# Masked cross-attention block with layer norms, residuals and frequency-domain feed-forward

A Trainium2 kernel in raw Bass, and a series of changes to it. Each change is traced through the code, then its result is given.

The kernel works on 16 chunks of 256 rows, each split into four slots of four heads, and every engine walks the same slot index v from `V0` to `V1` in its own unrolled loop. `plan` lists the fills: transposes, projections and feed-forward products that the tensor engine writes into the PSUM banks `G`; the scalar engine drains some of them with `hi`, and the vector engine drains every one with `lo`. Scores go to the banks `A`, are multiplied by the mask into `zs`, exponentiated, transposed through `PB`, and weighted with the values in `CX`. Pool does the layer-norm arithmetic, the softmax biases, the spread reciprocals and the low halves of the context. Ordering between engines comes from counting semaphores such as `g_done`, `g_hi`, `g_free`, `p_nb` and `p_rz`.

## The inputs

The reference program's inputs, by name, type and shape:

~~~text
x: float32 [2, 2048, 512]
ctx_1024: float32 [2, 128, 512]
mask_Bx1xSxS2_fk0: float32 [2, 1, 2048, 128]
L0_xattn_wq_w: float32 [512, 512]
L0_xattn_wq_b: float32 [512]
L0_xattn_wk_w: float32 [512, 512]
L0_xattn_wk_b: float32 [512]
L0_xattn_wv_w: float32 [512, 512]
L0_xattn_wv_b: float32 [512]
L0_xattn_wo_w: float32 [512, 512]
L0_xattn_wo_b: float32 [512]
L0_ffn_w_freq_real: float32 [512, 512]
L0_ffn_w_freq_imag: float32 [512, 512]
L0_ffn_bias: float32 [512]
~~~

## The kernel

This version passes the check below.

~~~python
from contextlib import ExitStack
import concourse.bass as bass
from concourse import mybir
ALU = mybir.AluOpType
ACT = mybir.ActivationFunctionType
AX = mybir.AxisListType
F32 = mybir.dt.float32
F32R = mybir.dt.float32r
F16 = mybir.dt.float16
D = 512
NB = 2
S = 2048
KEYS = 128
CH = 256
NC = NB * S // CH
NS = 4 * NC
V0, V1 = -13, NS + 15
NEG = 1e9
MASK_SCALE = 1e-9 / 32.0 ** 0.5
EPS = 1e-5
NX = 6
NM = 3
NZ = 3
NO = 4
def plan():
    fills, slots = [], {}
    early = {
        -10: [("CT", 0), ("CT", 1)],
        -9: [("K", 0)],
        -8: [("K", 1)],
        -7: [("V", 0), ("V", 1)],
        -3: [("U", 0)], -2: [("U", 1)], -1: [("U", 2)], 0: [("U", 3)],
        3: [("M", 0)], 4: [("M", 1)], 5: [("M", 2)], 6: [("M", 3)],
    }
    for v in range(V0, V1):
        c, r = divmod(v, 4)
        g = {
            0: [("Q", c + 1, 1), ("WO", c - 2, 0), ("XT", c + 2, 0)],
            1: [("WO", c - 2, 1), ("XT", c + 2, 1)],
            2: [("Q", c + 2, 0), ("T2", c - 2, 0), ("FF", c - 3, 1)],
            3: [("T2", c - 2, 1), ("FF", c - 2, 0)],
        }[r]
        g = [f for f in g if 0 <= f[1] < NC] + early.get(v, [])
        base = len(fills)
        fills += g
        gs = [("G", base + i) for i in range(len(g))]
        items = gs[:1]
        if 0 <= v - 2 < NS:
            items += [("PT", v - 2, 0), ("PT", v - 2, 1)]
        if 0 <= v + 1 < NS:
            items += [("S", v + 1, 0), ("S", v + 1, 1)]
        items += gs[1:2]
        if 0 <= v - 3 < NS:
            items += [("PV", v - 3)]
        items += gs[2:]
        slots[v] = (items, [base + i for i in range(len(g))])
    return fills, slots
def build(nc, x, ctx_in, mask, wq, bq, wk, bk, wv, bv, wo, bo, lparts, tables, bf, eye, out):
    fills, slots = plan()
    at = {f: n for n, f in enumerate(fills)}
    with ExitStack() as stack:
        def sem(name):
            return stack.enter_context(nc.semaphore(name))
        base = 16512
        top = nc.sbuf_usable_end
        stack.enter_context(nc.sbuf_tensor("arena", [128, (top - base) // 4 - 16], F32))
        pos = [base]
        def sb(name, shape, dt, where=None):
            n = 2 if dt == F16 else 4
            for s in shape[1:]:
                n *= s
            n = (n + 31) // 32 * 32
            a = pos[0] if where is None else where
            if where is None:
                pos[0] += n
            assert a + n <= top, (name, a + n, top)
            return nc.alloc_sbuf_tensor_at(name, shape, dt, offset=a), a
        xs, _ = sb("xs", [128, NX, 2, D], F32)
        xn, _ = sb("xn", [128, 2, D], F32)
        xth, _ = sb("xth", [128, 4, CH], F32R)
        xtl, _ = sb("xtl", [128, 4, CH], F32R)
        wqh, _ = sb("wqh", [128, 4, D], F32R)
        wql, _ = sb("wql", [128, 4, D], F32R)
        woh, _ = sb("woh", [128, 4, D], F32R)
        wol, _ = sb("wol", [128, 4, D], F32R)
        mh, _ = sb("mh", [128, 4, D], F32R)
        ml, _ = sb("ml", [128, 4, D], F32R)
        qh, _ = sb("qh", [128, 4, CH], F16)
        ql, _ = sb("ql", [128, 4, CH], F16)
        qs0, _ = sb("qs0", [128, 4, 4, CH], F16)
        qs1, a_qs1 = sb("qs1", [128, 4, 4, CH], F16)
        qs = [qs0, qs1]
        ks, _ = sb("ks", [128, 4, 4, NB, KEYS], F16)
        vs, _ = sb("vs", [128, NB, D], F32)
        ones, _ = sb("ones", [128, 128], F32)
        ident, _ = sb("ident", [128, 128], F32)
        ms, _ = sb("ms", [128, NM, 2, KEYS], F32)
        zs, a_zs = sb("zs", [128, NZ, 2, 4, KEYS], F32)
        pt, a_pt = sb("pt", [128, 2, 4, CH], F32)
        rec, _ = sb("rec", [128, 2, CH], F32)
        ch, a_ch = sb("ch", [128, 2, 4, CH], F32R)
        cl, _ = sb("cl", [128, 2, 4, CH], F32R)
        x1, _ = sb("x1", [128, NO, D], F32)
        x1n, _ = sb("x1n", [128, 2, D], F32)
        rzb, _ = sb("rzb", [128, 2, 8, 32], F32)
        cn, _ = sb("cn", [128, 2, CH], F32)
        x1h, a_x1h = sb("x1h", [128, 2, 4, 128], F32R)
        x1l, _ = sb("x1l", [128, 2, 4, 128], F32R)
        bob, _ = sb("bob", [128, D], F32)
        bfb, _ = sb("bfb", [128, D], F32)
        bqc, _ = sb("bqc", [128, 4], F32)
        bkc, _ = sb("bkc", [128, 4], F32)
        bvr, _ = sb("bvr", [1, D], F32)
        half, _ = sb("half", [128, 2], F32)
        st1, _ = sb("st1", [128, 2, 6], F32)
        ag1, _ = sb("ag1", [128, 2, 2, 2], F32)
        sm1, _ = sb("sm1", [128, 2, 3, 2], F32)
        st2, _ = sb("st2", [128, 2, 6], F32)
        ag2, _ = sb("ag2", [128, 2, 2], F32)
        sm2, _ = sb("sm2", [128, 2, 4], F32)
        nmin, _ = sb("nmin", [128, 4, 8], F32)
        nbias, _ = sb("nbias", [128, 4, 8], F32)
        zsum, _ = sb("zsum", [128, 4, 8], F32)
        rz, _ = sb("rz", [128, 4, 8], F32)
        us, a_us = sb("us", [128, 4, D], F32)
        wvs, a_wv = sb("wvs", [128, 4, D], F32)
        wks, _ = sb("wks", [128, 4, D], F32, a_zs)
        cxs, _ = sb("cxs", [128, NB, D], F32, a_zs + 8192)
        cxt, _ = sb("cxt", [128, NB, 4, KEYS], F32, a_pt)
        kh, _ = sb("kh", [128, 4, NB, KEYS], F16, a_qs1)
        kl, _ = sb("kl", [128, 4, NB, KEYS], F16, a_qs1 + 2048)
        lp, _ = sb("lp", [128, 16, 512], F32, a_ch)
        assert a_ch + 32768 == a_x1h
        tb, _ = sb("tb", [128, 4, D], F32, a_x1h)
        wqs, _ = sb("wqs", [128, 4, D], F32, a_us)
        wos, _ = sb("wos", [128, 4, D], F32, a_wv)
        bank = [stack.enter_context(nc.psum_tensor(f"bank{i}", [128, 512], F32)) for i in range(8)]
        A, PB, CX, G = bank[0:3], bank[3:5], bank[5], bank[6:8]
        d_x = [sem(f"d_x{i}") for i in range(NX)]
        d_m = [sem(f"d_m{i}") for i in range(NM)]
        d_q = [sem(f"d_q{i}") for i in range(2)]
        d_o = [sem(f"d_o{i}") for i in range(NO)]
        d_eye, d_cx, d_wq, d_wk, d_wv, d_wo = (sem(f"d_{n}") for n in ("eye", "cx", "wq", "wk", "wv", "wo"))
        d_b, d_lp, d_tb, d_ks = (sem(f"d_{n}") for n in ("b", "lp", "tb", "ks"))
        g_done, sc_done, pt_done, pv_done = (sem(n) for n in ("g_done", "sc_done", "pt_done", "pv_done"))
        g_hi, ex_done, pt_copied, ch_done = (sem(n) for n in ("g_hi", "ex_done", "pt_copied", "ch_done"))
        w_hi, rc_done = sem("w_hi"), sem("rc_done")
        g_free, tt_done, eq_done, mn_done = (sem(n) for n in ("g_free", "tt_done", "eq_done", "mn_done"))
        rz_done, cn_done, s1_done, a1_done, s2_done, a2_done, w_lo = (
            sem(n) for n in ("rz_done", "cn_done", "s1_done", "a1_done", "s2_done", "a2_done", "w_lo"))
        p_const, p_ms, p_nb, p_cl, p_n1, p_xb, p_n2, p_x1b, p_sm, p_l, p_rz = (
            sem(n) for n in ("p_const", "p_ms", "p_nb", "p_cl", "p_n1", "p_xb", "p_n2", "p_x1b", "p_sm", "p_l", "p_rz"))
        hi_count = {}
        for n, f in enumerate(fills):
            if f[0] in ("XT", "Q", "T2", "M", "K"):
                hi_count[n] = len(hi_count) + 1
        def tile_of(c, t):
            return 2 * c + t
        x_d = x.rearrange("b (c t p) d -> p (b c) t d", t=2, p=128)
        m_d = mask.rearrange("b o (c t p) k -> p (b o c) t k", t=2, p=128)
        o_d = out.rearrange("b (n p) d -> p (b n) d", p=128)
        def w_view(w):
            return w.rearrange("(k p) n -> p k n", p=128)
        block = stack.enter_context(nc.Block())
        @block.sync
        def _(sp):
            def load_x(c):
                if c >= NX:
                    sp.wait_ge(g_free, at["WO", c - NX, 1] + 1)
                sp.dma_start(xs[:, c % NX], x_d[:, c]).then_inc(d_x[c % NX], 16)
            def load_mask(c):
                if c >= NM:
                    sp.wait_ge(tt_done, 2 * (4 * (c - NM) + 3) + 2)
                sp.dma_start(ms[:, c % NM], m_d[:, c]).then_inc(d_m[c % NM], 16)
            def stack_q(c):
                sp.wait_ge(g_free, at["Q", c, 1] + 1)
                if c == 1:
                    sp.wait_ge(d_ks, 12 * 16)
                if c >= 2:
                    sp.wait_ge(sc_done, 2 * (4 * (c - 2) + 3) + 2)
                for j in range(4):
                    for k, src in enumerate((qh, ql, qh)):
                        sp.dma_start(qs[c % 2][32 * k:32 * k + 32, :, j, :],
                                     src[32 * j:32 * j + 32, :, :]).then_inc(d_q[c % 2], 16)
            def store(c, t):
                n = tile_of(c, t)
                sp.wait_ge(g_free, at["FF", c, t] + 1)
                sp.dma_start(o_d[:, n], x1[:, n % NO, :]).then_inc(d_o[n % NO], 16)
            load_x(0)
            sp.dma_start(ident[:], eye).then_inc(d_eye, 16)
            sp.dma_start(cxs[:], ctx_in.rearrange("b k d -> k b d")).then_inc(d_cx, 16)
            sp.dma_start(wks[:], w_view(wk)).then_inc(d_wk, 16)
            sp.dma_start(wqs[:], w_view(wq)).then_inc(d_wq, 16)
            sp.dma_start(bqc[:], bq).then_inc(d_b, 16)
            sp.dma_start(bkc[:], bk).then_inc(d_b, 16)
            sp.dma_start(bvr[:], bv.rearrange("(o n) -> o n", o=1)).then_inc(d_b, 16)
            sp.dma_start(bob[:], bo.rearrange("(o n) -> o n", o=1).broadcast_to([128, D])).then_inc(d_b, 16)
            sp.dma_start(bfb[:], bf.rearrange("(o n) -> o n", o=1).broadcast_to([128, D])).then_inc(d_b, 16)
            sp.dma_start(wvs[:], w_view(wv)).then_inc(d_wv, 16)
            load_x(1)
            load_mask(0)
            for i in range(4):
                sp.dma_start(lp[:, 4 * i:4 * i + 4, :], lparts[:, 4 * i:4 * i + 4, :]).then_inc(d_lp, 16)
            sp.dma_start(tb[:], tables).then_inc(d_tb, 16)
            load_x(2)
            sp.wait_ge(g_free, at["K", 1] + 1)
            for j in range(4):
                for k, src in enumerate((kh, kh, kl)):
                    sp.dma_start(ks[32 * k:32 * k + 32, :, j, :, :].rearrange("p g b k -> p g (b k)"),
                                 src[32 * j:32 * j + 32].rearrange("p g b k -> p g (b k)")).then_inc(d_ks, 16)
            sp.wait_ge(g_done, at["V", 1] + 1)
            sp.dma_start(wos[:], w_view(wo)).then_inc(d_wo, 16)
            for v in range(V0, V1):
                c, r = divmod(v, 4)
                if r == 1 and 0 <= c + 1 < NC:
                    stack_q(c + 1)
                if r == 2 and 3 <= c + 4 < NC:
                    load_x(c + 4)
                if r == 0 and 1 <= c + 1 < NC:
                    load_mask(c + 1)
                if r == 0 and 0 <= c - 3 < NC:
                    store(c - 3, 0)
                if r == 3 and 0 <= c - 3 < NC:
                    store(c - 3, 1)
            for i in range(NO):
                sp.wait_ge(d_o[i], 16 * len(range(i, 2 * NC, NO)))
        @block.tensor
        def _(pe):
            def split_mm(o, pairs):
                mm = []
                for (h, l), (m, n) in pairs:
                    mm += [(h, m), (h, n), (l, m)]
                for i, (a, b) in enumerate(mm):
                    last = pe.matmul(o, a, b, start=(i == 0), stop=(i == len(mm) - 1))
                return last
            def full_mm(o, pairs):
                for i, (a, b) in enumerate(pairs):
                    last = pe.matmul(o, a, b, start=(i == 0), stop=(i == len(pairs) - 1))
                return last
            def fill(n):
                kind, c, *rest = fills[n]
                f = rest[0] if rest else 0
                o = G[n % 2]
                if n >= 2:
                    pe.wait_ge(g_free, n - 1)
                if kind == "CT":
                    if c == 0:
                        pe.wait_ge(d_eye, 16)
                        pe.wait_ge(d_cx, 16)
                    for k in range(4):
                        last = pe.transpose(o[:, 128 * k:128 * k + 128], cxs[:, c, 128 * k:128 * k + 128], ident[:])
                elif kind == "K":
                    pe.wait_ge(d_wk, 16)
                    pe.wait_ge(g_free, at["CT", 1] + 1)
                    for i in range(2):
                        g = 2 * c + i
                        last = full_mm(o[:, 256 * i:256 * i + 256],
                                       [(wks[:, k, 128 * g:128 * g + 128], cxt[:, :, k, :]) for k in range(4)])
                elif kind == "V":
                    pe.wait_ge(d_wv, 16)
                    pe.wait_ge(d_b, 5 * 16)
                    pe.wait_ge(p_const, 1)
                    last = full_mm(o[:], [(cxt[:, c, k, :], wvs[:, k, :]) for k in range(4)]
                                   + [(ones[0:1, :], bvr[:])])
                elif kind == "U":
                    pe.wait_ge(p_l, 12)
                    pe.wait_ge(d_tb, 16)
                    u, dt = divmod(c, 2)
                    pairs = []
                    for part in range(2):
                        for k in range(2):
                            lhs = lp[:, 4 * (2 * u + part), 256 * k + 128 * dt:256 * k + 128 * dt + 128]
                            pairs.append((lhs, tb[:, 2 * part + k, :]))
                    last = full_mm(o[:], pairs)
                elif kind == "M":
                    pe.wait_ge(g_free, at["U", 3] + 1)
                    last = full_mm(o[:], [(us[:, k, 128 * c:128 * c + 128], tb[:, k, :]) for k in range(4)])
                elif kind == "XT":
                    pe.wait_ge(p_n1, 2 * c + 2)
                    for i in range(2):
                        for t in range(2):
                            a = 256 * i + 128 * t
                            k = 2 * f + i
                            last = pe.transpose(o[:, a:a + 128], xn[:, t, 128 * k:128 * k + 128], ident[:])
                elif kind == "Q":
                    pe.wait_ge(w_lo, 1)
                    pe.wait_ge(g_free, at["XT", c, 1] + 1)
                    for i in range(2):
                        g = slice(128 * (2 * f + i), 128 * (2 * f + i) + 128)
                        last = split_mm(o[:, 256 * i:256 * i + 256],
                                        [((wqh[:, k, g], wql[:, k, g]), (xth[:, k, :], xtl[:, k, :]))
                                         for k in range(4)])
                elif kind == "WO":
                    pe.wait_ge(w_lo, 2)
                    pe.wait_ge(ch_done, 4 * c + 4)
                    pe.wait_ge(p_cl, 4 * c + 4)
                    g = slice(128 * f, 128 * f + 128)
                    last = split_mm(o[:], [((ch[:, c % 2, k, g], cl[:, c % 2, k, g]), (woh[:, k, :], wol[:, k, :]))
                                           for k in range(4)])
                elif kind == "T2":
                    pe.wait_ge(p_n2, tile_of(c, f) + 1)
                    for k in range(4):
                        last = pe.transpose(o[:, 128 * k:128 * k + 128], x1n[:, f, 128 * k:128 * k + 128], ident[:])
                elif kind == "FF":
                    pe.wait_ge(g_free, max(at["T2", c, f], at["M", 3]) + 1)
                    last = split_mm(o[:], [((x1h[:, f, k, :], x1l[:, f, k, :]), (mh[:, k, :], ml[:, k, :]))
                                           for k in range(4)])
                last.then_inc(g_done, 1)
            def scores(s, t):
                n = 2 * s + t
                c, g = divmod(s, 4)
                if s == 0:
                    pe.wait_ge(d_ks, 12 * 16)
                if g == 0:
                    pe.wait_ge(d_q[c % 2], 12 * 16 * (c // 2 + 1))
                if n >= 3:
                    pe.wait_ge(tt_done, n - 2)
                for j in range(4):
                    last = pe.matmul(A[n % 3][:, 128 * j:128 * j + 128], qs[c % 2][0:96, g, j, 128 * t:128 * t + 128],
                                     ks[0:96, g, j, c // (NC // NB), :], start=True, stop=True)
                last.then_inc(sc_done, 1)
            def turn(s, f):
                n = 2 * s + f
                pe.wait_ge(ex_done, s + 1)
                if n >= 2:
                    pe.wait_ge(pt_copied, n - 1)
                for i in range(2):
                    for t in range(2):
                        a = 256 * i + 128 * t
                        last = pe.transpose(PB[f][:, a:a + 128], zs[:, s % NZ, t, 2 * f + i, :], ident[:])
                last.then_inc(pt_done, 1)
            def weigh(s):
                c, g = divmod(s, 4)
                b = c // (NC // NB)
                pe.wait_ge(pt_copied, 2 * s + 2)
                if s >= 1:
                    pe.wait_ge(cn_done, s)
                else:
                    pe.wait_ge(g_free, at["V", 1] + 1)
                pe.wait_ge(p_rz, s + 1)
                for t in range(2):
                    pe.transpose(CX[:, 256 + 128 * t:384 + 128 * t],
                                 rzb[:, s % 2, 4 * t:4 * t + 4, :], ident[:])
                for j in range(4):
                    h = 32 * (4 * g + j)
                    last = pe.matmul(CX[32 * j:32 * j + 32, 0:256], vs[:, b, h:h + 32],
                                     pt[:, s % 2, j, :], start=True, stop=True)
                last.then_inc(pv_done, 1)
            for v in range(V0, V1):
                for item in slots[v][0]:
                    if item[0] == "S":
                        scores(*item[1:])
                    elif item[0] == "G":
                        fill(item[1])
                    elif item[0] == "PT":
                        turn(*item[1:])
                    else:
                        weigh(item[1])
        @block.scalar
        def _(act):
            def hi(n):
                if n not in hi_count:
                    return
                kind, c, *rest = fills[n]
                f = rest[0] if rest else 0
                src = G[n % 2]
                act.wait_ge(g_done, n + 1)
                if kind == "XT":
                    last = act.copy(xth[:, 2 * f:2 * f + 2, :], src[:])
                elif kind == "T2":
                    last = act.copy(x1h[:, f, :, :], src[:])
                elif kind == "M":
                    last = act.copy(mh[:, c, :], src[:])
                elif kind == "K":
                    if c == 0:
                        act.wait_ge(d_b, 5 * 16)
                    for i in range(2):
                        g = 2 * c + i
                        last = act.activation(kh[:, g], src[:, 256 * i:256 * i + 256].rearrange(
                            "p (b k) -> p b k", b=NB), ACT.Identity, bias=bkc[:, g:g + 1])
                elif kind == "Q":
                    if f == 0 and c >= 1:
                        act.wait_ge(d_q[(c - 1) % 2], 12 * 16 * ((c - 1) // 2 + 1))
                    for i in range(2):
                        g = 2 * f + i
                        last = act.activation(qh[:, g, :], src[:, 256 * i:256 * i + 256], ACT.Identity,
                                              bias=bqc[:, g:g + 1])
                last.then_inc(g_hi, 1)
            def exps(s, t):
                if t == 0:
                    act.wait_ge(p_nb, s + 1)
                for j in range(4):
                    z = zs[:, s % NZ, t, j, :]
                    i = 4 * t + j
                    last = act.activation(z, z, ACT.Exp, bias=nbias[:, s % 4, i:i + 1], scale=-NEG,
                                          accum_out=zsum[:, s % 4, i:i + 1])
                if t == 1:
                    last.then_inc(ex_done, 1)
            def copy_pt(s, f):
                act.wait_ge(pt_done, 2 * s + f + 1)
                if f == 0 and s >= 2:
                    act.wait_ge(pv_done, s - 1)
                act.copy(pt[:, s % 2, 2 * f:2 * f + 2, :], PB[f][:]).then_inc(pt_copied, 1)
            def copy_rec(s):
                act.wait_ge(pv_done, s + 1)
                act.copy(rec[:, s % 2, :], CX[:, 256:512]).then_inc(rc_done, 1)
            def ctx_hi(s):
                c, g = divmod(s, 4)
                act.wait_ge(cn_done, s + 1)
                if g == 0 and c >= 2:
                    act.wait_ge(g_done, at["WO", c - 2, 1] + 1)
                act.copy(ch[:, c % 2, g, :], cn[:, s % 2, :]).then_inc(ch_done, 1)
            for v in range(V0, V1):
                g = slots[v][1]
                if v == -9:
                    act.wait_ge(d_wq, 16)
                    act.copy(wqh[:], wqs[:]).then_inc(w_hi, 1)
                if v == 1:
                    act.wait_ge(d_wo, 16)
                    act.copy(woh[:], wos[:]).then_inc(w_hi, 1)
                if 0 <= v - 4 < NS:
                    ctx_hi(v - 4)
                if 0 <= v - 1 < NS:
                    exps(v - 1, 0)
                for n in g[:1]:
                    hi(n)
                if 0 <= v - 2 < NS:
                    copy_pt(v - 2, 0)
                    copy_pt(v - 2, 1)
                if 0 <= v - 1 < NS:
                    exps(v - 1, 1)
                for n in g[1:2]:
                    hi(n)
                if 0 <= v - 3 < NS:
                    copy_rec(v - 3)
                for n in g[2:]:
                    hi(n)
        @block.vector
        def _(dve):
            def lo(n):
                kind, c, *rest = fills[n]
                f = rest[0] if rest else 0
                src = G[n % 2]
                if n in hi_count:
                    dve.wait_ge(g_hi, hi_count[n])
                else:
                    dve.wait_ge(g_done, n + 1)
                if kind == "CT":
                    last = dve.tensor_copy(cxt[:, c], src[:].rearrange("p (k n) -> p k n", k=4))
                elif kind == "V":
                    last = dve.tensor_copy(vs[:, c, :], src[:])
                elif kind == "U":
                    last = dve.tensor_scalar(us[:, c, :], src[:], 1.0 / D, None, ALU.mult)
                elif kind == "M":
                    last = dve.tensor_tensor(ml[:, c, :], src[:], mh[:, c, :].bitcast(F32), ALU.subtract)
                elif kind == "XT":
                    last = dve.tensor_tensor(xtl[:, 2 * f:2 * f + 2, :],
                                             src[:].rearrange("p (k n) -> p k n", k=2),
                                             xth[:, 2 * f:2 * f + 2, :].bitcast(F32), ALU.subtract)
                elif kind == "T2":
                    last = dve.tensor_tensor(x1l[:, f, :, :], src[:].rearrange("p (k n) -> p k n", k=4),
                                             x1h[:, f, :, :].bitcast(F32), ALU.subtract)
                elif kind == "K":
                    for i in range(2):
                        g = 2 * c + i
                        last = dve.scalar_tensor_tensor(
                            out=kl[:, g], in0=src[:, 256 * i:256 * i + 256].rearrange("p (b k) -> p b k", b=NB),
                            scalar=bkc[:, g:g + 1], in1=kh[:, g], op0=ALU.add, op1=ALU.subtract)
                elif kind == "Q":
                    for i in range(2):
                        g = 2 * f + i
                        last = dve.scalar_tensor_tensor(
                            out=ql[:, g, :], in0=src[:, 256 * i:256 * i + 256], scalar=bqc[:, g:g + 1],
                            in1=qh[:, g, :], op0=ALU.add, op1=ALU.subtract)
                elif kind == "WO":
                    n1 = tile_of(c, f)
                    dve.wait_ge(p_xb, n1 + 1)
                    if n1 >= NO:
                        dve.wait_ge(d_o[n1 % NO], 16 * (n1 // NO))
                    last = dve.tensor_tensor(x1[:, n1 % NO, :], src[:], xs[:, c % NX, f, :], ALU.add)
                elif kind == "FF":
                    n1 = tile_of(c, f)
                    dve.wait_ge(p_x1b, n1 + 1)
                    last = dve.tensor_tensor(x1[:, n1 % NO, :], src[:], x1[:, n1 % NO, :], ALU.add)
                last.then_inc(g_free, 1)
            def mask_mul(s, t):
                n = 2 * s + t
                c = s // 4
                dve.wait_ge(sc_done, n + 1)
                dve.wait_ge(p_ms, c + 1)
                if t == 0 and s >= NZ:
                    dve.wait_ge(pt_done, 2 * (s - NZ) + 2)
                dve.tensor_tensor(zs[:, s % NZ, t], A[n % 3][:].rearrange("p (h k) -> p h k", h=4),
                                  ms[:, c % NM, t, :].unsqueeze(1).broadcast_to([128, 4, KEYS]),
                                  ALU.mult).then_inc(tt_done, 1)
            def zero_to_neg(s):
                z = zs[:, s % NZ].rearrange("p t h k -> p (t h k)")
                dve.wait_ge(tt_done, 2 * s + 2)
                dve.scalar_tensor_tensor(out=z, in0=z, scalar=0.0, in1=z, op0=ALU.is_equal,
                                         op1=ALU.subtract).then_inc(eq_done, 1)
            def least(s):
                dve.wait_ge(eq_done, s + 1)
                dve.tensor_reduce(nmin[:, s % 4, :], zs[:, s % NZ].rearrange("p t h k -> p (t h) k"),
                                  AX.X, ALU.min).then_inc(mn_done, 1)
            def recip(s):
                dve.wait_ge(ex_done, s + 1)
                dve.reciprocal(rz[:, s % 4, :], zsum[:, s % 4, :]).then_inc(rz_done, 1)
            def ctx_norm(s):
                dve.wait_ge(rc_done, s + 1)
                if s >= 2:
                    dve.wait_ge(p_cl, s - 1)
                dve.tensor_tensor(cn[:, s % 2, :], CX[:, 0:256], rec[:, s % 2, :], ALU.mult).then_inc(cn_done, 1)
            def stats1(c, t):
                n = tile_of(c, t)
                if t == 0:
                    dve.wait_ge(d_x[c % NX], 16 * (c // NX + 1))
                    if c >= 2:
                        dve.wait_ge(p_n1, 2 * (c - 2) + 2)
                dve.bn_stats(st1[:, t, :], xs[:, c % NX, t, :]).then_inc(s1_done, 1)
                dve.wait_ge(s1_done, n + 1)
                dve.bn_aggr(ag1[:, c % 2, t, :], st1[:, t, :]).then_inc(a1_done, 1)
            def stats2(c, t):
                n = tile_of(c, t)
                dve.wait_ge(g_free, at["WO", c, t] + 1)
                if n >= 2:
                    dve.wait_ge(p_n2, n - 1)
                dve.bn_stats(st2[:, t, :], x1[:, n % NO, :]).then_inc(s2_done, 1)
                dve.wait_ge(s2_done, n + 1)
                dve.bn_aggr(ag2[:, t, :], st2[:, t, :]).then_inc(a2_done, 1)
            for v in range(V0, V1):
                c, r = divmod(v, 4)
                g = slots[v][1]
                if v == -9:
                    dve.wait_ge(w_hi, 1)
                    dve.tensor_tensor(wql[:], wqs[:], wqh[:].bitcast(F32), ALU.subtract).then_inc(w_lo, 1)
                if v == 1:
                    dve.wait_ge(w_hi, 2)
                    dve.tensor_tensor(wol[:], wos[:], woh[:].bitcast(F32), ALU.subtract).then_inc(w_lo, 1)
                if 0 <= v - 2 < NS:
                    recip(v - 2)
                if 0 <= v < NS:
                    mask_mul(v, 0)
                    mask_mul(v, 1)
                if 0 <= v - 4 < NS:
                    ctx_norm(v - 4)
                if 0 <= v < NS:
                    zero_to_neg(v)
                for n in g[:1]:
                    lo(n)
                if 0 <= v < NS:
                    least(v)
                for n in g[1:]:
                    lo(n)
                if r == 1 and 0 <= c + 3 < NC:
                    stats1(c + 3, 0)
                if r == 2 and 0 <= c + 3 < NC:
                    stats1(c + 3, 1)
                if r == 0 and 0 <= c - 2 < NC:
                    stats2(c - 2, 0)
                if r == 1 and 0 <= c - 2 < NC:
                    stats2(c - 2, 1)
        @block.gpsimd
        def _(pool):
            small = [0]
            def step(ins):
                small[0] += 1
                ins.then_inc(p_sm, 1)
                pool.wait_ge(p_sm, small[0])
            def norm1(c):
                pool.wait_ge(a1_done, 2 * c + 2)
                a, m = ag1[:, c % 2], sm1[:, c % 2]
                step(pool.tensor_scalar(m[:, 0, :], a[:, :, 1], EPS, None, ALU.add))
                step(pool.tensor_tensor(m[:, 1, :], m[:, 0, :], half[:], ALU.pow))
                step(pool.tensor_scalar(m[:, 2, :], a[:, :, 0], -1.0, None, ALU.mult))
                if c >= 1:
                    pool.wait_ge(g_done, at["XT", c - 1, 1] + 1)
                for t in range(2):
                    pool.tensor_scalar(xn[:, t, :], xs[:, c % NX, t, :], m[:, 2, t:t + 1], m[:, 1, t:t + 1],
                                       ALU.add, ALU.mult).then_inc(p_n1, 1)
            def add_bo(c, t):
                if c == 0 and t == 0:
                    pool.wait_ge(d_b, 5 * 16)
                pool.wait_ge(p_n1, 2 * c + t + 1)
                z = xs[:, c % NX, t, :]
                pool.tensor_tensor(z, z, bob[:], ALU.add).then_inc(p_xb, 1)
            def norm2(c, t):
                n = tile_of(c, t)
                pool.wait_ge(a2_done, n + 1)
                m = sm2[:, t]
                step(pool.tensor_scalar(m[:, 0:1], ag2[:, t, 1:2], EPS, None, ALU.add))
                step(pool.tensor_tensor(m[:, 1:2], m[:, 0:1], half[:, 0:1], ALU.pow))
                step(pool.tensor_scalar(m[:, 2:3], ag2[:, t, 0:1], -1.0, None, ALU.mult))
                if n >= 2:
                    pool.wait_ge(g_done, at["T2", c - 1, t] + 1)
                z = x1[:, n % NO, :]
                pool.tensor_scalar(x1n[:, t, :], z, m[:, 2:3], m[:, 1:2], ALU.add, ALU.mult).then_inc(p_n2, 1)
                pool.wait_ge(p_n2, n + 1)
                pool.tensor_tensor(z, z, bfb[:], ALU.add).then_inc(p_x1b, 1)
            def scale_mask(c):
                pool.wait_ge(d_m[c % NM], 16 * (c // NM + 1))
                z = ms[:, c % NM]
                pool.tensor_scalar(z, z, MASK_SCALE, None, ALU.mult).then_inc(p_ms, 1)
            def bias(s):
                pool.wait_ge(mn_done, s + 1)
                if s >= 4:
                    pool.wait_ge(ex_done, s - 3)
                pool.tensor_scalar(nbias[:, s % 4, :], nmin[:, s % 4, :], NEG, None, ALU.mult).then_inc(p_nb, 1)
            def spread(s):
                pool.wait_ge(rz_done, s + 1)
                if s >= 2:
                    pool.wait_ge(pv_done, s - 1)
                pool.tensor_copy(rzb[:, s % 2], rz[:, s % 4, :].unsqueeze(2).broadcast_to([128, 8, 32])).then_inc(p_rz, 1)
            def ctx_lo(s):
                c, g = divmod(s, 4)
                pool.wait_ge(ch_done, s + 1)
                pool.tensor_tensor(cl[:, c % 2, g, :], cn[:, s % 2, :], ch[:, c % 2, g, :].bitcast(F32),
                                   ALU.subtract).then_inc(p_cl, 1)
            def fold():
                n = [0]
                def op(i, j, o):
                    n[0] += 1
                    pool.tensor_tensor(lp[:, i, :], lp[:, i, :], lp[:, j, :], o).then_inc(p_l, 1)
                    pool.wait_ge(p_l, n[0])
                pool.wait_ge(d_lp, 4 * 16)
                for q, (o1, o2) in enumerate(((ALU.add, ALU.add), (ALU.subtract, ALU.add),
                                              (ALU.add, ALU.subtract), (ALU.subtract, ALU.subtract))):
                    op(4 * q, 4 * q + 1, o1)
                    op(4 * q + 2, 4 * q + 3, o1)
                    op(4 * q, 4 * q + 2, o2)
            pool.memset(ones[:], 1.0).then_inc(p_const, 1)
            pool.memset(half[:], -0.5).then_inc(p_const, 1)
            pool.wait_ge(p_const, 2)
            for v in range(V0, V1):
                c, r = divmod(v, 4)
                if v == -7:
                    fold()
                if 0 <= v - 2 < NS:
                    spread(v - 2)
                if 0 <= v - 4 < NS:
                    ctx_lo(v - 4)
                if r == 1 and 0 <= c - 2 < NC:
                    norm2(c - 2, 0)
                if r == 2 and 0 <= c - 2 < NC:
                    norm2(c - 2, 1)
                if r == 3 and 0 <= c + 3 < NC:
                    norm1(c + 3)
                if r == 2 and 0 <= c + 1 < NC:
                    scale_mask(c + 1)
                if 0 <= v < NS:
                    bias(v)
                if r == 3 and 0 <= c + 3 < NC:
                    add_bo(c + 3, 0)
                if r == 0 and 0 <= c + 2 < NC:
                    add_bo(c + 2, 1)
def host_layout(wr, wi):
    import numpy as np
    n = D // 2
    k = np.arange(n)
    p, q = k, (D - k) % D
    z = np.zeros((n, n), wr.dtype)
    def four(m):
        return [m[np.ix_(p, p)].copy(), m[np.ix_(q, p)].copy(), m[np.ix_(p, q)].copy(), m[np.ix_(q, q)].copy()]
    l1 = four(wr)
    a, b, c, d = four(wi)
    a[0], b[0], c[0], d[0] = wr[n, p], z[0], wr[n, q], z[0]
    l2 = [a, b, c, d]
    c, d, a, b = four(wi)
    a[:, 0], b[:, 0], c[:, 0], d[:, 0] = wr[p, n], wr[q, n], z[0], z[0]
    l3 = [a, b, c, d]
    a, b, c, d = four(wr)
    a[0], b[0], c[0], d[0] = wi[n, q], wi[n, p], z[0], z[0]
    a[:, 0], b[:, 0], c[:, 0], d[:, 0] = wi[p, n], wi[q, n], z[0], z[0]
    a[0, 0], b[0, 0] = wr[n, n], z[0, 0]
    l4 = [a, b, c, d]
    parts = np.stack([m.reshape(2, 128, n).transpose(1, 0, 2).reshape(128, 2 * n) for m in l1 + l2 + l3 + l4], 1)
    return np.ascontiguousarray(parts)
def dft_tables():
    import numpy as np
    n = D // 2
    kj = np.outer(np.arange(n), np.arange(D)) % D
    c, s = np.cos(2 * np.pi * kj / D), np.sin(2 * np.pi * kj / D)
    c[0] = 0.5
    s[0] = 1.0 - 2.0 * (np.arange(D) % 2)
    t = np.concatenate([c, s]).astype(np.float32).reshape(4, 128, D).transpose(1, 0, 2)
    return np.ascontiguousarray(t)
def kernel(x, ctx_1024, mask_Bx1xSxS2_fk0, L0_xattn_wq_w, L0_xattn_wq_b, L0_xattn_wk_w, L0_xattn_wk_b,
           L0_xattn_wv_w, L0_xattn_wv_b, L0_xattn_wo_w, L0_xattn_wo_b, L0_ffn_w_freq_real,
           L0_ffn_w_freq_imag, L0_ffn_bias):
    import numpy as np
    import concourse.bacc as bacc
    from concourse.bass_utils import run_bass_kernel_spmd
    nc = bacc.Bacc("TRN2", target_bir_lowering=False, num_devices=1)
    arrays = {
        "in_x": x, "in_ctx": ctx_1024, "in_mask": mask_Bx1xSxS2_fk0,
        "in_wq": L0_xattn_wq_w, "in_bq": L0_xattn_wq_b, "in_wk": L0_xattn_wk_w, "in_bk": L0_xattn_wk_b,
        "in_wv": L0_xattn_wv_w, "in_bv": L0_xattn_wv_b, "in_wo": L0_xattn_wo_w, "in_bo": L0_xattn_wo_b,
        "in_lparts": host_layout(np.asarray(L0_ffn_w_freq_real), np.asarray(L0_ffn_w_freq_imag)),
        "in_tables": dft_tables(), "in_bf": L0_ffn_bias, "in_eye": np.eye(128, dtype=np.float32),
    }
    for n in ("in_bq", "in_bk"):
        arrays[n] = np.asarray(arrays[n]).reshape(4, 128).T
    arrays = {n: np.ascontiguousarray(a) for n, a in arrays.items()}
    args = [nc.dram_tensor(n, a.shape, mybir.dt.from_np(a.dtype), kind="ExternalInput").ap()
            for n, a in arrays.items()]
    args.append(nc.dram_tensor("out_0", (NB, S, D), F32, kind="ExternalOutput").ap())
    build(nc, *args)
    r = run_bass_kernel_spmd(nc, [arrays], core_ids=[0])
    return r.results[0]["out_0"]
~~~

## The check

Each version is built for the chip and then run in the instruction-level simulator with its race detector on. The run must end, and the outputs must be finite and agree with the reference within bounds. A version can fail by a data race (a PSUM bank conflict among them), a semaphore race, a deadlock, NaN or inf, wrong values, a read of memory that it has not written, or a refusal by the build. The simulator fills memory that was never written with NaN and refuses most reads of bytes that still belong to an earlier tile.

## Change 1, to the kernel above

~~~diff
--- before.py
+++ after.py
@@ -23,7 +23,7 @@
 NZ = 3
 NO = 4
 def plan():
-    fills, slots = [], {}
+    fills, slots, held = [], {}, []
     early = {
         -10: [("CT", 0), ("CT", 1)],
         -9: [("K", 0)],
@@ -53,7 +53,10 @@
         if 0 <= v - 3 < NS:
             items += [("PV", v - 3)]
         items += gs[2:]
-        slots[v] = (items, [base + i for i in range(len(g))])
+        here = [base + i for i in range(len(g))]
+        late = here[-1:] if g and g[-1][0] in ("XT", "FF") else []
+        slots[v] = (items, held, here[:len(here) - len(late)])
+        held = late
     return fills, slots
 def build(nc, x, ctx_in, mask, wq, bq, wk, bk, wv, bv, wo, bo, lparts, tables, bf, eye, out):
     fills, slots = plan()
@@ -135,7 +138,7 @@
         wqs, _ = sb("wqs", [128, 4, D], F32, a_us)
         wos, _ = sb("wos", [128, 4, D], F32, a_wv)
         bank = [stack.enter_context(nc.psum_tensor(f"bank{i}", [128, 512], F32)) for i in range(8)]
-        A, PB, CX, G = bank[0:3], bank[3:5], bank[5], bank[6:8]
+        A, PB, CX, G = bank[0:2], bank[2:4], bank[4], bank[5:8]
         d_x = [sem(f"d_x{i}") for i in range(NX)]
         d_m = [sem(f"d_m{i}") for i in range(NM)]
         d_q = [sem(f"d_q{i}") for i in range(2)]
@@ -240,9 +243,9 @@
             def fill(n):
                 kind, c, *rest = fills[n]
                 f = rest[0] if rest else 0
-                o = G[n % 2]
-                if n >= 2:
-                    pe.wait_ge(g_free, n - 1)
+                o = G[n % 3]
+                if n >= 3:
+                    pe.wait_ge(g_free, n - 2)
                 if kind == "CT":
                     if c == 0:
                         pe.wait_ge(d_eye, 16)
@@ -313,10 +316,10 @@
                     pe.wait_ge(d_ks, 12 * 16)
                 if g == 0:
                     pe.wait_ge(d_q[c % 2], 12 * 16 * (c // 2 + 1))
-                if n >= 3:
-                    pe.wait_ge(tt_done, n - 2)
+                if n >= 2:
+                    pe.wait_ge(tt_done, n - 1)
                 for j in range(4):
-                    last = pe.matmul(A[n % 3][:, 128 * j:128 * j + 128], qs[c % 2][0:96, g, j, 128 * t:128 * t + 128],
+                    last = pe.matmul(A[n % 2][:, 128 * j:128 * j + 128], qs[c % 2][0:96, g, j, 128 * t:128 * t + 128],
                                      ks[0:96, g, j, c // (NC // NB), :], start=True, stop=True)
                 last.then_inc(sc_done, 1)
             def turn(s, f):
@@ -363,7 +366,7 @@
                     return
                 kind, c, *rest = fills[n]
                 f = rest[0] if rest else 0
-                src = G[n % 2]
+                src = G[n % 3]
                 act.wait_ge(g_done, n + 1)
                 if kind == "XT":
                     last = act.copy(xth[:, 2 * f:2 * f + 2, :], src[:])
@@ -411,7 +414,7 @@
                     act.wait_ge(g_done, at["WO", c - 2, 1] + 1)
                 act.copy(ch[:, c % 2, g, :], cn[:, s % 2, :]).then_inc(ch_done, 1)
             for v in range(V0, V1):
-                g = slots[v][1]
+                held, g = slots[v][1:]
                 if v == -9:
                     act.wait_ge(d_wq, 16)
                     act.copy(wqh[:], wqs[:]).then_inc(w_hi, 1)
@@ -419,7 +422,9 @@
                     act.wait_ge(d_wo, 16)
                     act.copy(woh[:], wos[:]).then_inc(w_hi, 1)
                 if 0 <= v - 4 < NS:
-                    ctx_hi(v - 4)
+                    copy_rec(v - 4)
+                for n in held:
+                    hi(n)
                 if 0 <= v - 1 < NS:
                     exps(v - 1, 0)
                 for n in g[:1]:
@@ -429,18 +434,16 @@
                     copy_pt(v - 2, 1)
                 if 0 <= v - 1 < NS:
                     exps(v - 1, 1)
-                for n in g[1:2]:
-                    hi(n)
-                if 0 <= v - 3 < NS:
-                    copy_rec(v - 3)
-                for n in g[2:]:
+                if 0 <= v - 4 < NS:
+                    ctx_hi(v - 4)
+                for n in g[1:]:
                     hi(n)
         @block.vector
         def _(dve):
             def lo(n):
                 kind, c, *rest = fills[n]
                 f = rest[0] if rest else 0
-                src = G[n % 2]
+                src = G[n % 3]
                 if n in hi_count:
                     dve.wait_ge(g_hi, hi_count[n])
                 else:
@@ -490,7 +493,7 @@
                 dve.wait_ge(p_ms, c + 1)
                 if t == 0 and s >= NZ:
                     dve.wait_ge(pt_done, 2 * (s - NZ) + 2)
-                dve.tensor_tensor(zs[:, s % NZ, t], A[n % 3][:].rearrange("p (h k) -> p h k", h=4),
+                dve.tensor_tensor(zs[:, s % NZ, t], A[n % 2][:].rearrange("p (h k) -> p h k", h=4),
                                   ms[:, c % NM, t, :].unsqueeze(1).broadcast_to([128, 4, KEYS]),
                                   ALU.mult).then_inc(tt_done, 1)
             def zero_to_neg(s):
@@ -529,15 +532,13 @@
                 dve.bn_aggr(ag2[:, t, :], st2[:, t, :]).then_inc(a2_done, 1)
             for v in range(V0, V1):
                 c, r = divmod(v, 4)
-                g = slots[v][1]
+                held, g = slots[v][1:]
                 if v == -9:
                     dve.wait_ge(w_hi, 1)
                     dve.tensor_tensor(wql[:], wqs[:], wqh[:].bitcast(F32), ALU.subtract).then_inc(w_lo, 1)
                 if v == 1:
                     dve.wait_ge(w_hi, 2)
                     dve.tensor_tensor(wol[:], wos[:], woh[:].bitcast(F32), ALU.subtract).then_inc(w_lo, 1)
-                if 0 <= v - 2 < NS:
-                    recip(v - 2)
                 if 0 <= v < NS:
                     mask_mul(v, 0)
                     mask_mul(v, 1)
@@ -634,20 +635,20 @@
                 c, r = divmod(v, 4)
                 if v == -7:
                     fold()
-                if 0 <= v - 2 < NS:
-                    spread(v - 2)
-                if 0 <= v - 4 < NS:
-                    ctx_lo(v - 4)
+                if 0 <= v - 3 < NS:
+                    spread(v - 3)
                 if r == 1 and 0 <= c - 2 < NC:
                     norm2(c - 2, 0)
                 if r == 2 and 0 <= c - 2 < NC:
                     norm2(c - 2, 1)
                 if r == 3 and 0 <= c + 3 < NC:
                     norm1(c + 3)
+                if 0 <= v < NS:
+                    bias(v)
+                if 0 <= v - 4 < NS:
+                    ctx_lo(v - 4)
                 if r == 2 and 0 <= c + 1 < NC:
                     scale_mask(c + 1)
-                if 0 <= v < NS:
-                    bias(v)
                 if r == 3 and 0 <= c + 3 < NC:
                     add_bo(c + 3, 0)
                 if r == 0 and 0 <= c + 2 < NC:
~~~

It gives the fills three PSUM banks and the scores two, carries a slot's last XT or FF over as `held`, and changes the scalar, vector and Pool loops. Two things are to be checked: whether every fill in `slots`, `held` ones included, reaches `lo` and raises `g_free` in fill order, and whether every `rz_done` count that `spread` waits for is raised on the vector engine.

The vector loop unpacks `held, g = slots[v][1:]`, but calls `lo` only from `for n in g[:1]:` and `for n in g[1:]:`. `late` moves fill 10, XT(1, 0), into slot -3's `held` and fill 19, XT(2, 1), into slot 2's. The scalar loop runs `hi` for both; neither gets `lo`. After `lo(18)`, `g_free` stands at 18.

In slot 2 the tensor engine issues fill 20, Q(2, 0). `pe.wait_ge(g_free, n - 2)` asks for 18 and passes; `pe.wait_ge(g_free, at["XT", c, 1] + 1)` asks for 20. Only `lo` raises `g_free`, and the next call is `lo(20)`, waiting for `g_hi` 13. That comes from `hi(20)`, waiting for `g_done` 21, which fill 20 itself raises. The circle is closed.

`recip` keeps its definition but loses its call, so `spread(0)` in Pool slot 3 could never see `rz_done` 1. This second fault is not reached: Pool is still in slot 2 at `bias(2)`, which needs `least(2)`, queued behind `lo(20)`.

Verdict: it deadlocks.

Result: the version deadlocked.

~~~text
DeadlockException: Deadlock detected!
simulate(): machine quiescent with 51 timeline(s) still parked — deadlock:
  core 0 I-175: parked on SemWait { wait: SyncWait { sync_type: semaphore, id: 135, ant_name: Some("g_free"), wait_mode: sem_ge_imm, wait_value: Some(23), wait_reg: None }, receive_overhead_ns: 0 }
  core 0 I-4863: parked on SemWait { wait: SyncWait { sync_type: semaphore, id: 125, ant_name: Some("g_done"), wait_mode: sem_ge_imm, wait_value: Some(21), wait_reg: None }, receive_overhead_ns: 4 }
  core 0 I-6338: parked on SemWait { wait: SyncWait { sync_type: semaphore, id: 129, ant_name: Some("g_hi"), wait_mode: sem_ge_imm, wait_value: Some(13), wait_reg: None }, receive_overhead_ns: 7 }
[cut]
~~~

## Change 2, to the kernel above

This one passes the check and is taken as given; later changes start from it.

~~~diff
--- before.py
+++ after.py
@@ -23,7 +23,7 @@
 NZ = 3
 NO = 4
 def plan():
-    fills, slots = [], {}
+    fills, slots, held = [], {}, []
     early = {
         -10: [("CT", 0), ("CT", 1)],
         -9: [("K", 0)],
@@ -53,7 +53,10 @@
         if 0 <= v - 3 < NS:
             items += [("PV", v - 3)]
         items += gs[2:]
-        slots[v] = (items, [base + i for i in range(len(g))])
+        here = [base + i for i in range(len(g))]
+        late = here[-1:] if g and g[-1][0] in ("XT", "FF") else []
+        slots[v] = (items, held, here[:len(here) - len(late)])
+        held = late
     return fills, slots
 def build(nc, x, ctx_in, mask, wq, bq, wk, bk, wv, bv, wo, bo, lparts, tables, bf, eye, out):
     fills, slots = plan()
@@ -135,7 +138,7 @@
         wqs, _ = sb("wqs", [128, 4, D], F32, a_us)
         wos, _ = sb("wos", [128, 4, D], F32, a_wv)
         bank = [stack.enter_context(nc.psum_tensor(f"bank{i}", [128, 512], F32)) for i in range(8)]
-        A, PB, CX, G = bank[0:3], bank[3:5], bank[5], bank[6:8]
+        A, PB, CX, G = bank[0:2], bank[2:4], bank[4], bank[5:8]
         d_x = [sem(f"d_x{i}") for i in range(NX)]
         d_m = [sem(f"d_m{i}") for i in range(NM)]
         d_q = [sem(f"d_q{i}") for i in range(2)]
@@ -240,9 +243,9 @@
             def fill(n):
                 kind, c, *rest = fills[n]
                 f = rest[0] if rest else 0
-                o = G[n % 2]
-                if n >= 2:
-                    pe.wait_ge(g_free, n - 1)
+                o = G[n % 3]
+                if n >= 3:
+                    pe.wait_ge(g_free, n - 2)
                 if kind == "CT":
                     if c == 0:
                         pe.wait_ge(d_eye, 16)
@@ -313,10 +316,10 @@
                     pe.wait_ge(d_ks, 12 * 16)
                 if g == 0:
                     pe.wait_ge(d_q[c % 2], 12 * 16 * (c // 2 + 1))
-                if n >= 3:
-                    pe.wait_ge(tt_done, n - 2)
+                if n >= 2:
+                    pe.wait_ge(tt_done, n - 1)
                 for j in range(4):
-                    last = pe.matmul(A[n % 3][:, 128 * j:128 * j + 128], qs[c % 2][0:96, g, j, 128 * t:128 * t + 128],
+                    last = pe.matmul(A[n % 2][:, 128 * j:128 * j + 128], qs[c % 2][0:96, g, j, 128 * t:128 * t + 128],
                                      ks[0:96, g, j, c // (NC // NB), :], start=True, stop=True)
                 last.then_inc(sc_done, 1)
             def turn(s, f):
@@ -363,7 +366,7 @@
                     return
                 kind, c, *rest = fills[n]
                 f = rest[0] if rest else 0
-                src = G[n % 2]
+                src = G[n % 3]
                 act.wait_ge(g_done, n + 1)
                 if kind == "XT":
                     last = act.copy(xth[:, 2 * f:2 * f + 2, :], src[:])
@@ -411,7 +414,7 @@
                     act.wait_ge(g_done, at["WO", c - 2, 1] + 1)
                 act.copy(ch[:, c % 2, g, :], cn[:, s % 2, :]).then_inc(ch_done, 1)
             for v in range(V0, V1):
-                g = slots[v][1]
+                held, g = slots[v][1:]
                 if v == -9:
                     act.wait_ge(d_wq, 16)
                     act.copy(wqh[:], wqs[:]).then_inc(w_hi, 1)
@@ -419,7 +422,9 @@
                     act.wait_ge(d_wo, 16)
                     act.copy(woh[:], wos[:]).then_inc(w_hi, 1)
                 if 0 <= v - 4 < NS:
-                    ctx_hi(v - 4)
+                    copy_rec(v - 4)
+                for n in held:
+                    hi(n)
                 if 0 <= v - 1 < NS:
                     exps(v - 1, 0)
                 for n in g[:1]:
@@ -429,18 +434,16 @@
                     copy_pt(v - 2, 1)
                 if 0 <= v - 1 < NS:
                     exps(v - 1, 1)
-                for n in g[1:2]:
-                    hi(n)
-                if 0 <= v - 3 < NS:
-                    copy_rec(v - 3)
-                for n in g[2:]:
+                if 0 <= v - 4 < NS:
+                    ctx_hi(v - 4)
+                for n in g[1:]:
                     hi(n)
         @block.vector
         def _(dve):
             def lo(n):
                 kind, c, *rest = fills[n]
                 f = rest[0] if rest else 0
-                src = G[n % 2]
+                src = G[n % 3]
                 if n in hi_count:
                     dve.wait_ge(g_hi, hi_count[n])
                 else:
@@ -490,7 +493,7 @@
                 dve.wait_ge(p_ms, c + 1)
                 if t == 0 and s >= NZ:
                     dve.wait_ge(pt_done, 2 * (s - NZ) + 2)
-                dve.tensor_tensor(zs[:, s % NZ, t], A[n % 3][:].rearrange("p (h k) -> p h k", h=4),
+                dve.tensor_tensor(zs[:, s % NZ, t], A[n % 2][:].rearrange("p (h k) -> p h k", h=4),
                                   ms[:, c % NM, t, :].unsqueeze(1).broadcast_to([128, 4, KEYS]),
                                   ALU.mult).then_inc(tt_done, 1)
             def zero_to_neg(s):
@@ -529,28 +532,30 @@
                 dve.bn_aggr(ag2[:, t, :], st2[:, t, :]).then_inc(a2_done, 1)
             for v in range(V0, V1):
                 c, r = divmod(v, 4)
-                g = slots[v][1]
+                held, g = slots[v][1:]
                 if v == -9:
                     dve.wait_ge(w_hi, 1)
                     dve.tensor_tensor(wql[:], wqs[:], wqh[:].bitcast(F32), ALU.subtract).then_inc(w_lo, 1)
                 if v == 1:
                     dve.wait_ge(w_hi, 2)
                     dve.tensor_tensor(wol[:], wos[:], woh[:].bitcast(F32), ALU.subtract).then_inc(w_lo, 1)
-                if 0 <= v - 2 < NS:
-                    recip(v - 2)
                 if 0 <= v < NS:
                     mask_mul(v, 0)
                     mask_mul(v, 1)
+                for n in held:
+                    lo(n)
+                if 0 <= v < NS:
+                    zero_to_neg(v)
                 if 0 <= v - 4 < NS:
                     ctx_norm(v - 4)
-                if 0 <= v < NS:
-                    zero_to_neg(v)
                 for n in g[:1]:
                     lo(n)
                 if 0 <= v < NS:
                     least(v)
                 for n in g[1:]:
                     lo(n)
+                if 0 <= v - 2 < NS:
+                    recip(v - 2)
                 if r == 1 and 0 <= c + 3 < NC:
                     stats1(c + 3, 0)
                 if r == 2 and 0 <= c + 3 < NC:
~~~

## Change 3, on top of change 2

~~~diff
--- before.py
+++ after.py
@@ -436,7 +436,7 @@
                     exps(v - 1, 1)
                 if 0 <= v - 4 < NS:
                     ctx_hi(v - 4)
-                for n in g[1:]:
+                for n in g[:-1][1:]:
                     hi(n)
         @block.vector
         def _(dve):
@@ -639,20 +639,20 @@
                 c, r = divmod(v, 4)
                 if v == -7:
                     fold()
-                if 0 <= v - 2 < NS:
-                    spread(v - 2)
-                if 0 <= v - 4 < NS:
-                    ctx_lo(v - 4)
+                if 0 <= v - 3 < NS:
+                    spread(v - 3)
                 if r == 1 and 0 <= c - 2 < NC:
                     norm2(c - 2, 0)
                 if r == 2 and 0 <= c - 2 < NC:
                     norm2(c - 2, 1)
                 if r == 3 and 0 <= c + 3 < NC:
                     norm1(c + 3)
+                if 0 <= v < NS:
+                    bias(v)
+                if 0 <= v - 4 < NS:
+                    ctx_lo(v - 4)
                 if r == 2 and 0 <= c + 1 < NC:
                     scale_mask(c + 1)
-                if 0 <= v < NS:
-                    bias(v)
                 if r == 3 and 0 <= c + 3 < NC:
                     add_bo(c + 3, 0)
                 if r == 0 and 0 <= c + 2 < NC:
~~~

It changes the slice of fills for the scalar loop's last `hi` pass, and on Pool it runs `spread` one slot later and `bias` ahead of `ctx_lo`. Two things are to be checked: whether `spread` raises `p_rz` for each `weigh` without waiting on work behind that `weigh`, and whether every fill in `hi_count` gets its `hi`, so that `lo` finds its `g_hi` count.

Pool runs `spread(s)` first in slot s + 3, the slot in which the tensor engine runs `weigh(s)`. It waits for `rz_done` s + 1, from `recip(s)` in vector slot s + 2, and for `pv_done` s - 1, from `weigh(s - 2)`. Pool's slot s + 2 before it needs `least(s + 2)` and `ctx_hi(s - 2)`, both of slot s + 2. None of these stands behind `weigh(s)`, so this place holds.

In slot -8, `g` is [3, 4]: XT(0, 0) and K(1). `g[:1]` gives `hi(3)`; `g[:-1][1:]` of two entries is empty, so `hi(4)` never runs and `kh[:, 2]` and `kh[:, 3]` stay unwritten. `hi_count[4]` is 3. K(0) raises `g_hi` to 1, XT(0, 0) to 2, and `hi(5)`, XT(0, 1) in slot -7, to 3; fill 5 needs `g_free` 3, from `lo(0)` to `lo(2)`, and `p_n1` 2, for which fill 3 had already waited.

So `lo(4)` passes `dve.wait_ge(g_hi, hi_count[n])` on another fill's increment and reads `in1=kh[:, g]` at g = 2. The overlapping `qs1` is first filled by `stack_q(1)`, which waits for `g_free` 17, so the bytes were never written.

Verdict: it reads memory that it has not written, or goes out of bounds.

Result: the version read memory that it had not written, or went out of bounds.

~~~text
RuntimeError: Attempt to read data for sbuf tensor kh_100 (id: 58) accessed memory that's uninitialized
~~~

## Change 4, on top of change 2

~~~diff
--- before.py
+++ after.py
@@ -639,20 +639,20 @@
                 c, r = divmod(v, 4)
                 if v == -7:
                     fold()
-                if 0 <= v - 2 < NS:
-                    spread(v - 2)
-                if 0 <= v - 4 < NS:
-                    ctx_lo(v - 4)
+                if 0 <= v - 3 < NS:
+                    spread(v - 3)
                 if r == 1 and 0 <= c - 2 < NC:
                     norm2(c - 2, 0)
                 if r == 2 and 0 <= c - 2 < NC:
                     norm2(c - 2, 1)
                 if r == 3 and 0 <= c + 3 < NC:
                     norm1(c + 3)
+                if 0 <= v < NS:
+                    bias(v)
+                if 0 <= v - 4 < NS:
+                    ctx_lo(v - 4)
                 if r == 2 and 0 <= c + 1 < NC:
                     scale_mask(c + 1)
-                if 0 <= v < NS:
-                    bias(v)
                 if r == 3 and 0 <= c + 3 < NC:
                     add_bo(c + 3, 0)
                 if r == 0 and 0 <= c + 2 < NC:
~~~

It reorders the Pool loop so that `spread` runs one slot later and `bias` comes before `ctx_lo` and `scale_mask`. Two things are to be checked: whether `spread` raises `p_rz` for each `weigh` without depending on anything queued behind that `weigh`, and whether `ctx_lo`, now after `bias`, raises `p_cl` for `ctx_norm` and the WO fills without closing a cycle of waits.

`spread(s)` opens Pool slot s + 3, and `weigh(s)` in tensor slot s + 3 waits for `p_rz` s + 1. `spread(s)` waits for `pv_done` s - 1, from `weigh(s - 2)`, and `rz_done` s + 1, from `recip(s)` after the `lo` calls of vector slot s + 2. The `lo` calls before that `recip` need fills of tensor slot s + 2 at the latest, ahead of `weigh(s)`. Pool's slot s + 2 needs `least(s + 2)` for `bias(s + 2)` and scalar slot s + 2's `ctx_hi(s - 2)` for `ctx_lo(s - 2)`. Nothing named is queued behind `weigh(s)`.

`bias(v)` waits for `mn_done` v + 1 from `least(v)`. Ahead of that, `ctx_norm(v - 4)` waits for `p_cl` v - 5, raised by `ctx_lo(v - 6)` in Pool slot v - 2; `ctx_lo(v - 4)`, now behind `bias(v)`, is not in the chain. WO(c, 0) in tensor slot 4c + 8 waits for `p_cl` 4c + 4, from `ctx_lo(4c + 3)` in Pool slot 4c + 7. The `bias(4c + 7)` ahead of it rests on scores from tensor slot 4c + 6, so no cycle forms.

Verdict: it passes the check.

Result: the version passed the check.
